# A change to a kernel

A Trainium2 kernel in raw Bass. Each change is traced through the code before it is run; then its result is given, and at the end why.

## The inputs

From the reference program:

~~~python
kernel_name = 'mk_adaln_ffn_d1_seqx_r2_6d4edf'
~~~

The reference program's inputs, by name, type and shape:

~~~text
x: float32 [2, 2048, 512]
cond_64: float32 [2, 64]
mask_BxS_bf1: bool [2, 2048]
L0_cond_g_norm: float32 [512]
L0_cond_Wq: float32 [512, 1024]
L0_cond_Wkv: float32 [512, 128]
L0_cond_q_scale: float32 [64]
L0_cond_k_scale: float32 [64]
L0_cond_null_attn_bias: float32 [16]
L0_cond_w0: float32 [1, 512]
L0_cond_b0: float32 [512]
L0_cond_g0: float32 [512]
L0_cond_w1: float32 [512, 512]
L0_cond_b1: float32 [512]
L0_cond_g1: float32 [512]
L0_cond_w2: float32 [512, 16]
L0_cond_b2: float32 [16]
L0_cond_Wout: float32 [1024, 512]
L0_cond_g_out: float32 [512]
L0_ffn_packed_weight: int32 [65536]
L0_ffn_weight_scale: float32 [1]
L0_ffn_bias: float32 [512]
~~~

## The kernel

This version passes the check below. Parts that the changes do not touch are left out, as marked.

~~~python
from contextlib import ExitStack
import concourse.bass as bass
from concourse import mybir
from concourse.alu_op_type import AluOpType as ALU
F32 = mybir.dt.float32
F16 = mybir.dt.float16
BF16 = mybir.dt.bfloat16
I32 = mybir.dt.int32
U8 = mybir.dt.uint8
ACT = mybir.ActivationFunctionType
AX = mybir.AxisListType
P = 128
B = 2
S = 2048
D = 512
H = 16
DH = 64
KC = D // P
NT = S // P
# ... lines 20 to 26 left out
EPS = 1e-5
WSCALE = 64.0
UNIT = 64.0
# ... lines 30 to 32 left out
LEAD = 256
TABW = LEAD + S
# ... lines 35 to 43 left out
WORK = 16912
# ... lines 45 to 61 left out
def skewed(eng, n, stages, tail=None, after_first=None):
    top = max(lag for _, lag in stages)
    top += top % 2
    def step(s, known):
        for stage, lag in tail if tail and known and s >= n else stages:
            if not known or 0 <= s - lag < n:
                yield stage, lag
    for s in range(top):
        for stage, lag in step(s, True):
            stage(s - lag, (s - lag) % 2)
        if s == 0 and after_first:
            after_first()
    with eng.Fori(0, (n - top) // 2) as i:
        for u in range(2):
            for stage, lag in step(0, False):
                stage(i * 2 + (top + u - lag), (u - lag) % 2)
# ... lines 78 to 83 stand in the diff
    with ExitStack() as ctx:
        def sb(name, shape, dt):
            return ctx.enter_context(nc.sbuf_tensor(name, shape, dt))
        def sem(name):
            return ctx.enter_context(nc.semaphore(name))
        ps = ctx.enter_context(nc.psum_tensor("ps", [P, 8, 512], F32))
        ident = sb("ident", [P, P], F32)
        ident16 = sb("ident16", [P, P], F16)
        identb = sb("identb", [P, P], BF16)
        flip = sb("flip", [P, P], F32)
        flip16 = sb("flip16", [P, P], F16)
        pos = sb("pos", [P, NT], F32)
        ones_h = sb("ones_h", [H, P], F32)
        minus_half = sb("minus_half", [P, H + 1], F32)
        wq = sb("wq", [P, 2, KC, H * DH], F16)
# ... lines 99 to 105 stand in the diff
        dequant = sb("dequant", [P, 1], F32)
        qs_b = sb("qs_b", [P, DH], F32)
        qk_scale = sb("qk_scale", [P, DH], F32)
        null_v = sb("null_v", [P, VW], F32)
        null_shift = sb("null_shift", [P, H], F32)
        mask8 = sb("mask8", [P, B * NT], U8)
# ... lines 112 to 119 left out
        work = sb("work", [P, WORK], F32)
        cursor = [0]
        def carve(region, *shape):
            n = 1
            for s in shape:
                n *= s
            a = region[:, cursor[0]:cursor[0] + n]
            cursor[0] += n
            if len(shape) == 2:
                return a.rearrange("p (a b) -> p a b", a=shape[0])
            if len(shape) == 3:
                return a.rearrange("p (a b c) -> p a b c", a=shape[0], b=shape[1])
            return a
# ... lines 133 to 159 left out
        mv = sb("mv", [P, 2, 2], F32)
        ve = sb("ve", [P, 2, 1], F32)
        rstd = sb("rstd", [P, 2, 1], F32)
# ... lines 163 to 176 left out
        yq = carve(work, 2, D // 2).bitcast(BF16)
        yT = carve(work, 2, D // 2).bitcast(BF16).rearrange("p u (c r) -> p u c r", c=KC)
        xb = carve(work, 2, D)
        assert cursor[0] <= 11328
        cursor[0] = 11328
        o_fin = carve(work, 2, D)
        assert cursor[0] <= WORK - 4 * D
        amax = sb("amax", [P, 1], F32)
        amx = sb("amx", [P, 2, 1], F32)
        arec = sb("arec", [P, 1], F32)
        ascale = sb("ascale", [P, 1], F32)
        rowscale = sb("rowscale", [P, NT], F32)
        flat = qo[:, :, :].rearrange("p h s -> p (h s)")
        cursor[0] = 0
# ... lines 191 to 198 stand in the diff
        bias_t = carve(flat, TABW)[0:H, :]
        nk_b, nk_w, nk_n = (carve(flat, DH) for _ in range(3))
        assert cursor[0] <= H * S // 2
        cursor[0] = 11328 - 7 * D
        packed_sb = carve(work, D).bitcast(I32)
        tern_i = carve(work, KC, D).bitcast(I32)
        tern = carve(work, KC, D // 2).bitcast(BF16)
        cursor[0] = 0
        wq_in = carve(work, KC * H * DH)
        wout_in = [carve(work, KC * D), None]
# ... lines 209 to 222 stand in the diff
        nb_b = sb("nb_b", [P, H], F32)
        ws_b = sb("ws_b", [P, 1], F32)
        qk_abs = sb("qk_abs", [P, 1], F32)
        bmax = sb("bmax", [H, 1], F32)
        bmax2 = sb("bmax2", [H, 1], F32)
        shift = sb("shift", [H, 1], F32)
        diag = sb("diag", [H, H], F32)
# ... lines 230 to 237 stand in the diff
        setup_chain, null_done, null_rs, wn_prod, wn_sum, rest_chain, rest_done = (sem(n) for n in (
# ... lines 239 to 246 stand in the diff
        b_st, b_mv, b_ve, b_rstd, b_xn, b_xT, b_xTh, b_xTl, b_proj, b_qc, b_sq, b_ss, b_ssm, b_rinv = (
            sem(n) for n in ("b_st", "b_mv", "b_ve", "b_rstd", "b_xn", "b_xT", "b_xTh", "b_xTl",
                             "b_proj", "b_qc", "b_sq", "b_ss", "b_ssm", "b_rinv"))
        ones_set = sem("ones_set")
        b_qn, b_kn, b_v, b_hi, b_lo, b_turned, b_ca, b_cd, b_snd, b_pn = (sem(n) for n in (
            "b_qn", "b_kn", "b_v", "b_hi", "b_lo", "b_turned", "b_ca", "b_cd", "b_snd", "b_pn"))
        tab_ld, scored, biased, expd, pv_done, summed, null_ready, o_low, o_added, o_den, o_rec, o_stored = (
            sem(n) for n in ("tab_ld", "scored", "biased", "expd", "pv_done", "summed", "null_ready", "o_low",
                             "o_added", "o_den", "o_rec", "o_stored"))
        low_dve, low_pool, b_vh, b_snp = (sem(n) for n in ("low_dve", "low_pool", "b_vh", "b_snp"))
        c_high, c_low, c_T, c_Tc, c_z, c_st, c_mv, c_ve, c_rstd, c_zn, c_y, c_am, c_amx, c_rec, c_as, c_rs = (
            sem(n) for n in ("c_high", "c_low", "c_T", "c_Tc", "c_z", "c_st", "c_mv", "c_ve", "c_rstd", "c_zn",
                             "c_y", "c_am", "c_amx", "c_rec", "c_as", "c_rs"))
        c_y1, c_y2, c_yq, c_yT, c_yTc, c_f, c_xb, c_fin = (sem(n) for n in (
            "c_y1", "c_y2", "c_yq", "c_yT", "c_yTc", "c_f", "c_xb", "c_fin"))
        CB = 2 * NU
# ... lines 263 to 287 stand in the diff
            sp.dma_start(wkv_in, Wkv.rearrange("(c p) n -> p c n", p=P)).then_inc(ld_proj, 16)
            sp.dma_start(null_v[:, 0:DH], bc(cond[1, :])).then_inc(ld_proj, 16)
            sp.dma_start(mask8[:, :], mask.rearrange("b (t p) -> p (b t)", p=P),
                         allow_slow_non_contiguous=True).then_inc(ld_mask, 16)
            for n in range(2):
                sp.dma_start(wout_in[n].rearrange("p (c n) -> p c n", c=KC),
                             Wout[n * D:(n + 1) * D, :].rearrange("(c p) n -> p c n", p=P)).then_inc(ld_out, 16)
            sp.dma_start(gout_b[:, :], bc(g_out)).then_inc(ld_out, 16)
            sp.dma_start(fbias_b[:, :], bc(f_bias)).then_inc(ld_out, 16)
            with sp.Fori(0, B) as b:
                def load_x(t, u):
                    sp.wait_ge(b_xn, NT * b + t + 1)
                    alone(sp)
                    sp.dma_start(x_in[:, u, :], x[b, bass.ds(t * P, P), :]).then_inc(x_ld[u], 16)
                skewed(sp, NT, [(load_x, 0)])
                sp.wait_ge(table_stored, 16)
                with sp.Fori(0, HP) as hp:
                    for i in BLOCKS:
                        k = UNITS.index((i, 4 * i + 3))
                        sp.wait_ge(biased, (b * HP + hp - 1) * NU + k + 1 + CB)
                        sp.wait_ge(tab_ld, 16 * ((b * HP + hp) * NB + turn(i)) + 16)
                        alone(sp)
                        src = bass.AP(table.tensor, hp * (2 * TABW) + 1 + P + 512 * i, [[1, P], [TABW, 2], [1, 512]])
                        sp.dma_start(tab[:, :, 512 * i:512 * i + 512], src).then_inc(tab_ld, 16)
                sp.wait_ge(expd, (b + 1) * HP * NU)
                alone(sp)
                def reload_x(t, u):
                    sp.wait_ge(c_xb, NT * b + t + 1)
                    alone(sp)
                    sp.dma_start(x_re[:, u, :], x[b, bass.ds((NT - 1 - t) * P, P), :]).then_inc(c_xr[u], 16)
# ... lines 318 to 324 stand in the diff
            pool.affine_select(out=ident[:, :], in_=ident[:, :], compare_op=ALU.not_equal, fill=1.0,
                               base=0, pattern=[[-1, P]], channel_multiplier=1).then_inc(consts, 1)
            pool.memset(flip[:, :], 0.0).then_inc(consts, 1)
            pool.wait_ge(consts, 3)
            pool.affine_select(out=flip[:, :], in_=flip[:, :], compare_op=ALU.not_equal, fill=1.0,
                               base=1 - P, pattern=[[1, P]], channel_multiplier=1).then_inc(consts, 1)
            pool.wait_ge(consts, 4)
            pool.tensor_copy(flip16[:, :], flip[:, :]).then_inc(consts, 1)
            pool.tensor_copy(ident16[:, :], ident[:, :]).then_inc(consts, 1)
            pool.tensor_copy(identb[:, :], ident[:, :]).then_inc(consts, 1)
            pool.iota(pos[:, :], pattern=[[P, NT]], base=0, channel_multiplier=1,
# ... lines 336 to 375 stand in the diff
                pool.tensor_tensor(to, src, gain.to_broadcast([P, KC, src.shape[2]]), ALU.mult
                                   ).then_inc(rest_chain, 1)
            pool.wait_ge(rest_chain, 3)
            pool.tensor_copy(w_rest[:, 0, :, :], w_gained).then_inc(rest_chain, 1)
            pool.wait_ge(rest_chain, 4)
            pool.tensor_tensor(w_rest[:, 1, :, :], w_gained, w_rest[:, 0, :, :], ALU.subtract
                               ).then_inc(rest_done, 1)
            with pool.Fori(0, B) as b:
                def b_power(t, u):
                    pool.wait_ge(b_ve, NT * b + t + 1)
                    pool.tensor_tensor(rstd[:, u, :], ve[:, u, :], minus_half[:, 0:1],
                                       ALU.pow).then_inc(b_rstd, 1)
# ... lines 388 to 413 left out
                def o_lows(t, u):
                    tile = t * -1 + (NT - 1)
                    pool.wait_ge(c_high, NT * b + t + 1)
                    pool.tensor_tensor(o_hl[:, u, 1, :].rearrange("p (h d) -> p h d", d=DH),
                                       o_all[:, :, bass.ds(tile, 1), :].squeeze(2),
                                       o_hl[:, u, 0, :].rearrange("p (h d) -> p h d", d=DH), ALU.subtract
                                       ).then_inc(c_low, 1)
                def c_power(t, u):
                    pool.wait_ge(c_ve, NT * b + t + 1)
                    pool.tensor_tensor(rstd[:, u, :], ve[:, u, :], minus_half[:, 0:1],
                                       ALU.pow).then_inc(c_rstd, 1)
                def c_gain(t, u):
                    pool.wait_ge(c_zn, NT * b + t + 1 + 2)
                    pool.wait_ge(c_y1, NT * b + t + 1)
                    pool.tensor_tensor(y[:, u, :], zn, gout_b[:, :], ALU.mult).then_inc(c_y, 1)
                def c_resid(t, u):
                    pool.wait_ge(c_xr[u], 8 * (NT * b + t - u) + 16)
                    pool.wait_ge(c_fin, NT * b + t + 1)
                    pool.tensor_tensor(xb[:, u, :], x_re[:, u, :], fbias_b[:, :], ALU.add).then_inc(c_xb, 1)
# ... lines 433 to 478 stand in the diff
                def b_xt(t, u):
                    g = NT * b + t
                    act.wait_ge(b_xT, g + 1 + 2)
                    act.wait_ge(b_proj, 3 * g + 3)
                    act.copy(xT[:, u, 0, :, :], ps[:, 0, :].rearrange("p (c r) -> p c r", c=KC)
                             ).then_inc(b_xTh, 1)
                def b_q(t, u):
                    g = NT * b + t
                    act.wait_ge(b_v, g + 1)
                    act.wait_ge(b_qn, g + 1)
                    act.wait_ge(b_snp, g + 1)
                    for n, w in enumerate((512, 512, REST)):
                        act.wait_ge(b_proj, 3 * g + n + 1 + 6)
                        act.copy(q_sb[:, u, 512 * n:512 * n + w], ps[:, 1 + n, 0:w]).then_inc(b_qc, 1)
# ... lines 493 to 524 left out
                def null_part(hp, i):
                    m = (b * HP + hp) * NB + turn(i)
                    act.wait_ge(o_added, 3 * m + 3)
                    for t in range(8):
                        last = act.activation(null_tmp[:, i % 2, t, :], null_v[:, :], ACT.Copy,
                                              scale=p_null[:, 4 * i + t // 2, bass.ds(2 * hp + t % 2, 1)])
                    last.then_inc(null_ready, 1)
                def store_o(hp, i):
# ... lines 533 to 535 left out
                    for t in range(8):
                        last = act.activation(o_all[:, bass.ds(2 * hp + t % 2, 1), 4 * i + t // 2, :].squeeze(1),
# ... lines 538 to 561 left out
                def c_turn(t, u):
                    g = NT * b + t
                    for a in range(2):
                        act.wait_ge(c_T, g + 1 + 2)
                        act.wait_ge(c_z, g + 1)
                        act.copy(oT[:, u, a, :, :],
                                 ps[:, a, :].bitcast(F16).rearrange("p (c r) -> p c r", r=P)).then_inc(c_Tc, 1)
                def c_yturn(t, u):
# ... lines 570 to 572 left out
                    act.copy(yT[:, u, :, :], ps[:, 4, 0:256].bitcast(BF16).rearrange("p (c r) -> p c r", c=KC)
                             ).then_inc(c_yTc, 1)
                def store(t, u):
                    act.wait_ge(c_fin, NT * b + t + 1 + 2)
                    act.dma_start(out[b, bass.ds((NT - 1 - t) * P, P), :], o_fin[:, u, :]).then_inc(c_out[u], 16)
                skewed(act, NT, [(o_highs, 0), (c_turn, 1), (c_yturn, 5), (store, 8)], after_first=store_last)
            for u in range(2):
# ... lines 580 to 675 stand in the diff
            dve.wait_ge(bias_chain, 2)
            dve.scalar_tensor_tensor(out=bmax[:, :], in0=qk_abs[0:H, :], scalar=8.0, in1=bmax2[:, :],
                                     op0=ALU.mult, op1=ALU.add).then_inc(bias_chain, 1)
            dve.wait_ge(bias_chain, 3)
            dve.tensor_scalar(shift[:, :], bmax[:, :], -1.0, HEADROOM, ALU.mult, ALU.add).then_inc(bias_chain, 1)
            dve.wait_ge(bias_chain, 4)
            dve.tensor_scalar(diag[:, :], ident[0:H, 0:H], shift[:, 0:1], None, ALU.mult).then_inc(bias_chain, 1)
            dve.tensor_scalar(bias_t[:, LEAD:TABW], bias_t[:, LEAD:TABW], shift[:, 0:1], None, ALU.add
                              ).then_inc(bias_done, 1)
            dve.wait_ge(shift_mm, 1)
            dve.tensor_tensor(null_shift[:, :], ps[:, 7, 0:H], nb_b[:, :], ALU.add).then_inc(null_shift_ok, 1)
            dve.wait_ge(ld_mask, 16)
            dve.tensor_scalar(maskf[:, :], mask8[:, :], 1.0 / WSCALE, None, ALU.mult).then_inc(setup_chain, 1)
            with dve.Fori(0, B) as b:
# ... lines 690 to 760 left out
                def bias(hp, k):
# ... lines 762 to 836 left out
                def c_quant(t, u):
# ... lines 838 to 853 left out
                    dve.tensor_scalar(y2, y1, -128.0, ROUND, ALU.max, ALU.add).then_inc(c_y2, 1)
                    dve.wait_ge(c_y2, g + 1)
                    dve.wait_ge(c_yT, g + 1)
                    dve.tensor_scalar(yq[:, u, :], y2, ROUND, None, ALU.subtract).then_inc(c_yq, 1)
                def c_final(t, u):
                    g = NT * b + t
                    dve.wait_ge(c_f, g + 1 + 2)
                    dve.wait_ge(c_xb, g + 1 + 2)
                    dve.wait_ge(c_rs, g + 1)
                    dve.wait_ge(c_out[u], 8 * (g - u) + 16)
                    dve.scalar_tensor_tensor(out=o_fin[:, u, :], in0=ps[:, 5 + u, :],
                                             scalar=rowscale[:, bass.ds(t, 1)], in1=xb[:, u, :],
                                             op0=ALU.mult, op1=ALU.add).then_inc(c_fin, 1)
# ... lines 867 to 913 stand in the diff
                    g = NT * b + t
                    pe.wait_ge(b_xn, g + 1 + 2)
                    pe.wait_ge(b_xTl, g + 1)
                    for c in range(KC):
                        last = pe.transpose(ps[:, 0, c * P:(c + 1) * P], xn[:, u, c * P:(c + 1) * P],
                                            ident[:, :])
                    last.then_inc(b_xT, 1)
                def b_project(t, u):
                    g = NT * b + t
                    pe.wait_ge(b_xTl, g + 1 + 1)
                    for n, w in enumerate((512, 512, REST)):
                        pe.wait_ge(b_qc, 3 * g + n + 1)
                        for k, (rows, cols) in enumerate(PASSES):
                            for c in range(KC):
                                right = wq[:, cols, c, 512 * n:512 * n + w] if n < 2 else w_rest[:, cols, c, :]
                                last = pe.matmul(ps[:, 1 + n, 0:w], xT[:, u, rows, c, :], right,
# ... lines 930 to 949 left out
                def score(hp, k):
# ... lines 951 to 956 left out
                    for e in range(2):
                        last = pe.matmul(ps[:, 2 * (k % 2) + e, c0:512], kT[:, 1, j * P:(j + 1) * P],
                                         qT[:, 2 * hp + e, 512 * i + c0:512 * i + 512], start=False, stop=True)
                    last.then_inc(scored, 1)
                def weigh(hp, k, q):
# ... lines 962 to 971 left out
                    for part, parts in enumerate((high, low)):
# ... lines 973 to 976 left out
                        for t in tiles:
                            s, e = t // 2, t % 2
                            last = pe.matmul(
# ... lines 980 to 1001 left out
                def c_turn(t, u):
# ... lines 1003 to 1005 left out
                    for a in range(2):
                        for c in range(2 * KC):
                            last = pe.transpose(ps[:, a, :].bitcast(F16)[:, c * P:(c + 1) * P],
                                                o_hl[:, u, a, c * P:(c + 1) * P], ident16[:, :])
                    last.then_inc(c_T, 1)
                def c_project(t, u):
# ... lines 1012 to 1014 left out
                    for k, (rows, cols) in enumerate(PASSES):
                        for c in range(2 * KC):
                            last = pe.matmul(ps[:, 2 + u, :], oT[:, u, rows, c, :], wout[:, cols, c, :],
                                             start=k == c == 0, stop=k == len(PASSES) - 1 and c == 2 * KC - 1)
                    last.then_inc(c_z, 1)
                def c_turn_y(t, u):
# ... lines 1021 to 1023 left out
                    for c in range(KC):
                        last = pe.transpose(ps[:, 4, 0:256].bitcast(BF16)[:, c * P:(c + 1) * P],
                                            yq[:, u, c * P:(c + 1) * P], identb[:, :])
                    last.then_inc(c_yT, 1)
                def c_ternary(t, u):
# ... lines 1029 to 1031 left out
                    for c in range(KC):
                        last = pe.matmul(ps[:, 5 + u, :], yT[:, u, c, :], ternT[:, c, :], start=c == 0,
# ... lines 1034 to 1056 left out
~~~

## The check

Each version is built for the chip and then run in the instruction-level simulator with its race detector on. The run must end, and the outputs must be finite and agree with the reference within bounds. A version can fail by a data race, a semaphore race, a deadlock, NaN or inf, wrong values, a read of memory that it has not written, or a refusal by the build. The simulator fills memory that was never written with NaN and refuses most reads of bytes that still belong to an earlier tile.

## Change 1, to the kernel above

~~~diff
--- before.py
+++ after.py
@@ -78,6 +78,14 @@
     for s in range(n, n + top):
         for stage, lag in step(s, True):
             stage(s - lag, (s - lag) % 2)
+def since(eng, semaphore, count):
+    if count > 0:
+        eng.wait_ge(semaphore, count)
+def pipeline(n, stages):
+    for s in range(n + max(lag for _, lag in stages)):
+        for stage, lag in stages:
+            if 0 <= s - lag < n:
+                stage(s - lag)
 def build(nc, x, cond, mask, g_norm, Wq, Wkv, q_scale, k_scale, null_bias, w0, b0, g0, w1, b1, g1,
           w2, b2, Wout, g_out, packed, w_scale, f_bias, out):
     table = nc.dram_tensor("bias_table", (H, TABW), F32, kind="Internal").ap()
@@ -99,7 +107,7 @@
         w_rest = sb("w_rest", [P, 2, KC, REST], F16)
         wout = sb("wout", [P, 2, 2 * KC, D], F16)
         gn = sb("gn", [P, KC], F32)
-        gn_piece = sb("gn_piece", [P, NT], F32)
+        gn_w = sb("gn_w", [P, KC], F32)
         ternT = sb("ternT", [P, KC, D], BF16)
         gout_b = sb("gout_b", [P, D], F32)
         fbias_b = sb("fbias_b", [P, D], F32)
@@ -191,8 +199,9 @@
         w1_sb = carve(flat, KC, D)
         w2_sb = carve(flat, KC, H)
         w0_b, b0_b, g0_b, b1_b, g1_b = (carve(flat, D) for _ in range(5))
-        hid = carve(flat, 2, 2, D)
-        hid_n = carve(flat, 2, D)
+        hid_e = carve(flat, 2, 2, D + 1)
+        hid = hid_e[:, :, :, 0:D]
+        hid_q = carve(flat, 2, D // 2 + 1).bitcast(BF16)
         hid_g = carve(flat, 2, 2, D)
         hid_s = carve(flat, 2, 2, D)
         hidT = carve(flat, 2, 2, D).rearrange("p l u (c r) -> p l u c r", c=KC)
@@ -209,14 +218,14 @@
         assert cursor[0] <= 11328 - 7 * D
         cursor[0] = 11328
         wout_in[1] = carve(work, KC * D)
-        null_prod = carve(work, 2, H * DH // KC)
+        null_prod = carve(work, H * DH)
         wkv_in = carve(work, KC, 2 * DH)
         w_null = carve(work, NT * H // KC)
         w_gained = carve(work, KC, REST)
         assert cursor[0] <= WORK - 2 * D
-        m_stats = sb("m_stats", [P, 2, 6], F32)
-        m_mv = sb("m_mv", [P, 2, 2, 2], F32)
-        m_ve = sb("m_ve", [P, 2, 2, 1], F32)
+        v_mean = sb("v_mean", [P, 3], F32)
+        w_mean = sb("w_mean", [P, KC], F32)
+        m_var = sb("m_var", [P, 2, 2, 1], F32)
         m_rstd = sb("m_rstd", [P, 2, 2, 1], F32)
         b2_c = sb("b2_c", [H, 1], F32)
         nb_c = sb("nb_c", [H, 1], F32)
@@ -230,8 +239,8 @@
         nk_ss = sb("nk_ss", [P, 1], F32)
         nk_sm = sb("nk_sm", [P, 1], F32)
         nk_r = sb("nk_r", [P, 1], F32)
-        ld_mlp, ld_mlp_w, ld_gain, ld_tern, ld_proj, ld_out, ld_mask = (sem(n) for n in (
-            "ld_mlp", "ld_mlp_w", "ld_gain", "ld_tern", "ld_proj", "ld_out", "ld_mask"))
+        ld_in, ld_w1, ld_mid, ld_w2, ld_small, ld_gain, ld_tern, ld_proj, ld_out, ld_mask = (sem(n) for n in (
+            "ld_in", "ld_w1", "ld_mid", "ld_w2", "ld_small", "ld_gain", "ld_tern", "ld_proj", "ld_out", "ld_mask"))
         consts = sem("consts")
         tern_chain, tern_ready, tern_turned, tern_copied = (sem(n) for n in (
             "tern_chain", "tern_ready", "tern_turned", "tern_copied"))
@@ -239,8 +248,9 @@
             "setup_chain", "null_done", "null_rs", "wn_prod", "wn_sum", "rest_chain", "rest_done"))
         w_gain, wq_high, wq_low, wo_high, wo_low = (sem(n) for n in (
             "w_gain", "wq_high", "wq_low", "wo_high", "wo_low"))
-        M = [{n: sem(f"m{l}_{n}") for n in ("h", "st", "mv", "ve", "rstd", "n", "g", "s", "T", "Tc", "mm")}
+        M = [{n: sem(f"m{l}_{n}") for n in ("h", "q", "rstd", "g", "s", "T", "Tc", "mm")}
              for l in range(2)]
+        centre, w_sums, w_centred = (sem(n) for n in ("centre", "w_sums", "w_centred"))
         bias_row, bias_chain, bias_done, shift_mm, null_shift_ok, table_stored = (sem(n) for n in (
             "bias_row", "bias_chain", "bias_done", "shift_mm", "null_shift_ok", "table_stored"))
         x_ld, c_xr, c_out = ([sem(f"{n}{u}") for u in range(2)] for n in ("x_ld", "c_xr", "c_out"))
@@ -263,25 +273,26 @@
         passed = sem("passed")
         def alone(eng):
             eng.sem_inc(passed, 1)
-        WQ_PIECE = KC * H * DH // NT
-        WO_PIECE = KC * D // NT
-        wq_parts = wq[:, :, :, :].rearrange("p a c n -> p a (c n)")
-        wo_parts = wout[:, :, :, :].rearrange("p a (z c) n -> p a z (c n)", z=2)
+        SPLIT_Q = {5 + 3 * c: c for c in range(KC)}
+        SPLIT_O = {6 + 3 * c: c for c in range(KC)}
         block = ctx.enter_context(nc.Block())
         @block.sync
         def _(sp):
             sp.sem_inc(tab_ld, 16)
             def bc(a):
                 return a.partition_broadcast(P)
+            for dst, src in ((w0_b, w0[0, :]), (b0_b, b0), (g0_b, g0)):
+                sp.dma_start(dst, bc(src)).then_inc(ld_in, 16)
+            sp.dma_start(w1_sb, w1.rearrange("(c p) n -> p c n", p=P)).then_inc(ld_w1, 16)
+            for dst, src in ((b1_b, b1), (g1_b, g1)):
+                sp.dma_start(dst, bc(src)).then_inc(ld_mid, 16)
             sp.dma_start(packed_sb, packed.rearrange("(p n) -> p n", n=D)).then_inc(ld_tern, 16)
-            for dst, src in ((w0_b, w0[0, :]), (b0_b, b0), (g0_b, g0), (b1_b, b1), (g1_b, g1),
-                             (nb_b[:, :], null_bias), (qs_b[:, :], q_scale), (qk_scale[:, :], k_scale),
+            sp.dma_start(w2_sb, w2.rearrange("(c p) n -> p c n", p=P)).then_inc(ld_w2, 16)
+            for dst, src in ((nb_b[:, :], null_bias), (qs_b[:, :], q_scale), (qk_scale[:, :], k_scale),
                              (nk_b, cond[0, :]), (ws_b[:, :], w_scale)):
-                sp.dma_start(dst, bc(src)).then_inc(ld_mlp, 16)
-            sp.dma_start(b2_c[:, :], b2.rearrange("(p o) -> p o", o=1)).then_inc(ld_mlp, 16)
-            sp.dma_start(nb_c[:, :], null_bias.rearrange("(p o) -> p o", o=1)).then_inc(ld_mlp, 16)
-            sp.dma_start(w1_sb, w1.rearrange("(c p) n -> p c n", p=P)).then_inc(ld_mlp_w, 16)
-            sp.dma_start(w2_sb, w2.rearrange("(c p) n -> p c n", p=P)).then_inc(ld_mlp_w, 16)
+                sp.dma_start(dst, bc(src)).then_inc(ld_small, 16)
+            sp.dma_start(b2_c[:, :], b2.rearrange("(p o) -> p o", o=1)).then_inc(ld_small, 16)
+            sp.dma_start(nb_c[:, :], null_bias.rearrange("(p o) -> p o", o=1)).then_inc(ld_small, 16)
             sp.dma_start(gn[:, :], g_norm.rearrange("(c p) -> p c", p=P),
                          allow_slow_non_contiguous=True).then_inc(ld_gain, 16)
             sp.dma_start(wq_in.rearrange("p (c n) -> p c n", c=KC), Wq.rearrange("(c p) n -> p c n", p=P)).then_inc(ld_proj, 16)
@@ -318,7 +329,7 @@
                 skewed(sp, NT, [(reload_x, 0)])
         @block.gpsimd
         def _(pool):
-            for s, n in ((M[0]["g"], 1), (M[1]["g"], 1), (b_lo, 4), (c_y, 1), (c_xb, 2)):
+            for s, n in ((b_lo, 4), (c_y, 1), (c_xb, 2)):
                 pool.sem_inc(s, n)
             pool.memset(ident[:, :], 0.0).then_inc(consts, 1)
             pool.wait_ge(consts, 1)
@@ -336,40 +347,47 @@
                       allow_small_or_imprecise_dtypes=True).then_inc(consts, 1)
             pool.memset(ones_h[:, :], 1.0).then_inc(consts, 1)
             pool.memset(minus_half[:, :], -0.5).then_inc(consts, 1)
+            pool.memset(hid_e[:, :, :, D:D + 1], (EPS * D) ** 0.5).then_inc(consts, 1)
             pool.memset(bias_t[:, 0:LEAD], MASKED).then_inc(consts, 1)
             pool.memset(null_v[:, DH:VW], 1.0).then_inc(consts, 1)
-            pool.wait_ge(consts, 12)
-            pool.wait_ge(null_done, 1)
-            pool.tensor_tensor(nk_r[:, :], nk_sm[:, :], minus_half[:, 0:1], ALU.pow).then_inc(null_rs, 1)
-            def m_power(layer):
-                def f(t, u):
-                    s = M[layer]
-                    pool.wait_ge(s["ve"], t + 1)
-                    pool.wait_ge(s["n"], t + 1)
-                    pool.tensor_tensor(m_rstd[:, layer, u, :], m_ve[:, layer, u, :], minus_half[:, 0:1],
-                                       ALU.pow).then_inc(s["rstd"], 1)
-                return f
+            pool.wait_ge(consts, 13)
             def m_gain(layer):
-                def f(t, u):
-                    s = M[layer]
-                    pool.wait_ge(s["n"], t + 1 + 2)
-                    pool.wait_ge(s["s"], t + 1)
-                    pool.tensor_tensor(hid_g[:, layer, u, :], hid_n[:, layer, :], (g0_b, g1_b)[layer],
+                def f(t):
+                    s, u = M[layer], t % 2
+                    if layer == 0:
+                        since(pool, ld_in, 16 * 3)
+                    else:
+                        since(pool, ld_mid, 16 * 2)
+                    pool.wait_ge(s["h"], t + 1)
+                    since(pool, s["s"], t - 1)
+                    pool.tensor_tensor(hid_g[:, layer, u, :], hid[:, layer, u, :], (g0_b, g1_b)[layer],
                                        ALU.mult).then_inc(s["g"], 1)
                 return f
-            def null_weigh(t, u):
+            def m_power(layer):
+                def f(t):
+                    s, u = M[layer], t % 2
+                    pool.wait_ge(s["q"], t + 1)
+                    since(pool, s["s"], t - 1)
+                    pool.tensor_tensor(m_rstd[:, layer, u, :], m_var[:, layer, u, :], minus_half[:, 0:1], ALU.pow
+                                       ).then_inc(s["rstd"], 1)
+                return f
+            def null_weigh(t):
+                if t == 2:
+                    pool.wait_ge(null_done, 1)
+                    pool.tensor_tensor(nk_r[:, :], nk_sm[:, :], minus_half[:, 0:1], ALU.pow).then_inc(null_rs, 1)
+                if t not in SPLIT_Q:
+                    return
+                c = SPLIT_Q[t]
                 pool.wait_ge(ld_proj, 16 * 3)
                 pool.wait_ge(setup_chain, 5)
-                pool.wait_ge(wn_sum, t + 1)
-                pool.tensor_tensor(null_prod[:, u, :].rearrange("p (h d) -> p h d", d=DH),
-                                   wq_in[:, bass.ds(t * WQ_PIECE, WQ_PIECE)].rearrange("p (h d) -> p h d", d=DH),
-                                   nk_n.unsqueeze(1).to_broadcast([P, WQ_PIECE // DH, DH]), ALU.mult
-                                   ).then_inc(wn_prod, 1)
-            pool.wait_ge(ld_mlp, 16 * 12)
-            skewed(pool, NT, [(m_power(0), 0), (m_gain(0), 1), (m_power(1), 5), (m_gain(1), 6), (null_weigh, 7)])
-            pool.wait_ge(wn_sum, NT + 2)
+                since(pool, wn_sum, c)
+                pool.tensor_tensor(null_prod.rearrange("p (h d) -> p h d", d=DH),
+                                   wq_in[:, c * H * DH:(c + 1) * H * DH].rearrange("p (h d) -> p h d", d=DH),
+                                   nk_n.unsqueeze(1).to_broadcast([P, H, DH]), ALU.mult).then_inc(wn_prod, 1)
+            pipeline(NT, [(m_gain(0), 0), (null_weigh, 0), (m_power(0), 0), (m_gain(1), 2), (m_power(1), 2)])
+            pool.wait_ge(wn_sum, KC)
             pool.wait_ge(w_gain, 1)
-            gain = gn_piece[:, :].rearrange("p (c n) -> p c n", c=KC)[:, :, 0:1]
+            gain = gn_w[:, :].unsqueeze(2)
             for to, src in ((w_gained[:, :, 0:DH], wkv_in[:, :, 0:DH]),
                             (w_gained[:, :, DH:DH + H], w_null.rearrange("p (c h) -> p c h", c=KC)),
                             (w_gained[:, :, DH + H:REST], wkv_in[:, :, DH:2 * DH])):
@@ -433,46 +451,60 @@
                 skewed(pool, NT, [(c_power, 3), (o_lows, 0), (c_gain, 3), (c_resid, 6)])
         @block.scalar
         def _(act):
-            act.wait_ge(consts, 12)
+            act.wait_ge(consts, 13)
+            act.wait_ge(w_sums, 2)
+            for c in range(KC):
+                act.activation(w1_sb[:, c, :], w1_sb[:, c, :], ACT.Identity, bias=w_mean[:, c:c + 1]
+                               ).then_inc(w_centred, 1)
+            def m_square(layer):
+                def f(t):
+                    s, u = M[layer], t % 2
+                    act.wait_ge(s["h"], t + 1)
+                    since(act, s["rstd"], t - 1)
+                    since(act, s["q"], t)
+                    act.activation(hid_q[:, layer, 0:D + 1], hid_e[:, layer, u, :], ACT.Square, scale=D ** -0.5,
+                                   accum_out=m_var[:, layer, u, :]).then_inc(s["q"], 1)
+                return f
             def m_silu(layer):
-                def f(t, u):
-                    s = M[layer]
-                    act.wait_ge(s["g"], t + 1 + 1)
-                    act.wait_ge(s["T"], t + 1)
-                    act.activation(hid_s[:, layer, u, :], hid_g[:, layer, u, :], ACT.Silu).then_inc(s["s"], 1)
+                def f(t):
+                    s, u = M[layer], t % 2
+                    act.wait_ge(s["g"], t + 1)
+                    act.wait_ge(s["rstd"], t + 1)
+                    since(act, s["T"], t - 1)
+                    act.activation(hid_s[:, layer, u, :], hid_g[:, layer, u, :], ACT.Silu,
+                                   scale=m_rstd[:, layer, u, :]).then_inc(s["s"], 1)
                 return f
             def m_copy(layer):
-                def f(t, u):
-                    s = M[layer]
-                    act.wait_ge(s["T"], t + 1 + 2)
-                    act.wait_ge(s["mm"], t + 1)
+                def f(t):
+                    s, u = M[layer], t % 2
+                    act.wait_ge(s["T"], t + 1)
+                    since(act, s["mm"], t - 1)
                     act.copy(hidT[:, layer, u, :, :], ps[:, layer, :].rearrange("p (c r) -> p c r", c=KC)
                              ).then_inc(s["Tc"], 1)
                 return f
-            def w_high(t, u):
-                act.wait_ge(ld_proj, 16 * 3)
-                act.activation(wq_parts[:, 0, bass.ds(t * WQ_PIECE, WQ_PIECE)],
-                               wq_in[:, bass.ds(t * WQ_PIECE, WQ_PIECE)], ACT.Copy,
-                               scale=gn_piece[:, bass.ds(t, 1)]).then_inc(wq_high, 1)
-                act.wait_ge(ld_out, 16 * 4)
-                for n in range(2):
-                    act.activation(wo_parts[:, 0, n, bass.ds(t * WO_PIECE, WO_PIECE)],
-                                   wout_in[n][:, bass.ds(t * WO_PIECE, WO_PIECE)], ACT.Copy,
-                                   scale=WSCALE).then_inc(wo_high, 1)
+            def w_high(t):
+                if t in SPLIT_Q:
+                    c = SPLIT_Q[t]
+                    act.wait_ge(w_gain, 1)
+                    act.wait_ge(ld_proj, 16 * 3)
+                    act.activation(wq[:, 0, c, :], wq_in[:, c * H * DH:(c + 1) * H * DH], ACT.Copy,
+                                   scale=gn_w[:, c:c + 1]).then_inc(wq_high, 1)
+                if t in SPLIT_O:
+                    c = SPLIT_O[t]
+                    act.wait_ge(ld_out, 16 * 4)
+                    for n in range(2):
+                        act.activation(wout[:, 0, n * KC + c, :], wout_in[n][:, c * D:(c + 1) * D], ACT.Copy,
+                                       scale=WSCALE).then_inc(wo_high, 1)
             for s in c_out:
                 act.sem_inc(s, 16)
-            act.sem_inc(M[0]["s"], 2)
-            act.sem_inc(M[1]["s"], 2)
-            act.sem_inc(M[0]["Tc"], 1)
-            act.sem_inc(M[1]["Tc"], 1)
             act.sem_inc(b_qc, 3)
             act.sem_inc(b_ca, 1)
             act.sem_inc(b_pn, 2)
             act.sem_inc(o_stored, 2)
             act.sem_inc(c_Tc, 1)
             act.sem_inc(c_yTc, 1)
-            act.wait_ge(w_gain, 1)
-            skewed(act, NT, [(m_copy(0), 3), (m_copy(1), 8), (m_silu(0), 2), (m_silu(1), 7), (w_high, 6)])
+            pipeline(NT, [(m_silu(1), 3), (m_silu(0), 1), (m_square(0), 0), (m_square(1), 2), (m_copy(1), 3),
+                          (m_copy(0), 1), (w_high, 0)])
             act.wait_ge(bias_done, 1)
             act.dma_start(table, bias_t).then_inc(table_stored, 16)
             with act.Fori(0, B) as b:
@@ -580,96 +612,104 @@
                 act.wait_ge(c_out[u], 16 * (B * NT // 2) + 16)
         @block.vector
         def _(dve):
-            for s, n in ((M[0]["n"], 2), (M[1]["n"], 2), (b_xn, 2), (b_v, 2), (b_qn, 2), (b_ss, 1),
+            for s, n in ((b_xn, 2), (b_v, 2), (b_qn, 2), (b_ss, 1),
                          (b_cd, 1), (b_xTl, 1), (b_snd, 1), (biased, CB), (o_added, 6), (c_y1, 2), (c_fin, 2),
-                         (c_zn, 2), (c_yq, 1), (M[1]["h"], 2), (bias_row, 2), (b_snp, 2), (wn_sum, 2)):
+                         (c_zn, 2), (c_yq, 1), (b_snp, 2)):
                 dve.sem_inc(s, n)
-            dve.wait_ge(ld_tern, 16)
-            for s in range(KC):
-                dve.tensor_scalar(tern_i[:, s, :], packed_sb, 2 * s, 3, ALU.logical_shift_right,
-                                  ALU.bitwise_and).then_inc(tern_chain, 1)
-            dve.wait_ge(tern_chain, KC)
-            dve.tensor_scalar(tern, tern_i, 1.0, None, ALU.subtract).then_inc(tern_ready, 1)
-            dve.wait_ge(ld_mlp, 16 * 12)
-            dve.tensor_tensor(qk_scale[:, :], qk_scale[:, :], qs_b[:, :], ALU.mult).then_inc(setup_chain, 1)
-            dve.tensor_tensor(nk_w, nk_b, nk_b, ALU.mult).then_inc(setup_chain, 1)
-            dve.wait_ge(setup_chain, 2)
-            dve.tensor_reduce(qk_abs[:, :], qk_scale[:, :], AX.X, ALU.max, apply_absolute_value=True
-                              ).then_inc(setup_chain, 1)
-            dve.tensor_reduce(nk_ss[:, :], nk_w, AX.X, ALU.add).then_inc(setup_chain, 1)
-            dve.wait_ge(setup_chain, 4)
-            dve.tensor_scalar(nk_sm[:, :], nk_ss[:, :], 1e-24, UNIT ** -2, ALU.max, ALU.mult
-                              ).then_inc(null_done, 1)
-            dve.wait_ge(consts, 12)
-            dve.wait_ge(null_rs, 1)
-            dve.scalar_tensor_tensor(out=nk_n, in0=nk_b, scalar=nk_r[:, 0:1],
-                                     in1=qk_scale[:, :], op0=ALU.mult, op1=ALU.mult).then_inc(setup_chain, 1)
-            dve.wait_ge(tern_turned, 1)
-            for k in range(2):
-                dve.tensor_copy(ternT[:, 2 * k:2 * k + 2, :],
-                                ps[:, 4 + k, :].bitcast(BF16).rearrange("p (c n) -> p c n", c=2)
-                                ).then_inc(tern_copied, 1)
-            dve.tensor_scalar(dequant[:, :], ws_b[:, :], 1.0 / 127.0, None, ALU.mult).then_inc(setup_chain, 1)
-            dve.wait_ge(ld_gain, 16)
-            dve.tensor_scalar(gn_piece[:, :].rearrange("p (c n) -> p c n", c=KC),
-                              gn[:, :].unsqueeze(2).to_broadcast([P, KC, NT // KC]), WSCALE, None, ALU.mult
-                              ).then_inc(w_gain, 1)
-            def w_low(t, u):
-                dve.wait_ge(w_gain, 1)
-                dve.wait_ge(ld_proj, 16 * 3)
-                dve.wait_ge(ld_out, 16 * 4)
-                dve.wait_ge(wq_high, t + 1)
-                dve.scalar_tensor_tensor(out=wq_parts[:, 1, bass.ds(t * WQ_PIECE, WQ_PIECE)],
-                                         in0=wq_in[:, bass.ds(t * WQ_PIECE, WQ_PIECE)],
-                                         scalar=gn_piece[:, bass.ds(t, 1)],
-                                         in1=wq_parts[:, 0, bass.ds(t * WQ_PIECE, WQ_PIECE)],
-                                         op0=ALU.mult, op1=ALU.subtract).then_inc(wq_low, 1)
-                dve.wait_ge(wo_high, 2 * t + 2)
-                for n in range(2):
-                    dve.scalar_tensor_tensor(out=wo_parts[:, 1, n, bass.ds(t * WO_PIECE, WO_PIECE)],
-                                             in0=wout_in[n][:, bass.ds(t * WO_PIECE, WO_PIECE)],
-                                             scalar=WSCALE,
-                                             in1=wo_parts[:, 0, n, bass.ds(t * WO_PIECE, WO_PIECE)],
-                                             op0=ALU.mult, op1=ALU.subtract).then_inc(wo_low, 1)
-            def null_sum(t, u):
-                dve.wait_ge(wn_prod, t + 1)
-                dve.tensor_reduce(w_null[:, bass.ds(t * (WQ_PIECE // DH), WQ_PIECE // DH)],
-                                  null_prod[:, u, :].rearrange("p (h d) -> p h d", d=DH), AX.X, ALU.add
-                                  ).then_inc(wn_sum, 1)
+            def centred(vector, k):
+                dve.tensor_reduce(v_mean[:, k:k + 1], vector, AX.X, ALU.add).then_inc(centre, 1)
+                dve.wait_ge(centre, 3 * k + 1)
+                dve.tensor_scalar(v_mean[:, k:k + 1], v_mean[:, k:k + 1], -1.0 / D, None, ALU.mult).then_inc(centre, 1)
+                dve.wait_ge(centre, 3 * k + 2)
+                dve.tensor_scalar(vector, vector, v_mean[:, k:k + 1], None, ALU.add).then_inc(centre, 1)
+            dve.wait_ge(ld_in, 16 * 3)
+            centred(w0_b, 0)
+            centred(b0_b, 1)
+            dve.wait_ge(centre, 6)
+            dve.wait_ge(consts, 13)
+            def w1_means():
+                dve.wait_ge(ld_w1, 16)
+                dve.tensor_reduce(w_mean[:, :], w1_sb, AX.X, ALU.add).then_inc(w_sums, 1)
+                dve.wait_ge(w_sums, 1)
+                dve.tensor_scalar(w_mean[:, :], w_mean[:, :], -1.0 / D, None, ALU.mult).then_inc(w_sums, 1)
+            def ternary_weights():
+                dve.wait_ge(ld_tern, 16)
+                for s in range(KC):
+                    dve.tensor_scalar(tern_i[:, s, :], packed_sb, 2 * s, 3, ALU.logical_shift_right,
+                                      ALU.bitwise_and).then_inc(tern_chain, 1)
+                dve.wait_ge(tern_chain, KC)
+                dve.tensor_scalar(tern, tern_i, 1.0, None, ALU.subtract).then_inc(tern_ready, 1)
+            def small_setup():
+                dve.wait_ge(ld_small, 16 * 7)
+                dve.tensor_tensor(qk_scale[:, :], qk_scale[:, :], qs_b[:, :], ALU.mult).then_inc(setup_chain, 1)
+                dve.tensor_tensor(nk_w, nk_b, nk_b, ALU.mult).then_inc(setup_chain, 1)
+                dve.wait_ge(setup_chain, 2)
+                dve.tensor_reduce(qk_abs[:, :], qk_scale[:, :], AX.X, ALU.max, apply_absolute_value=True
+                                  ).then_inc(setup_chain, 1)
+                dve.tensor_reduce(nk_ss[:, :], nk_w, AX.X, ALU.add).then_inc(setup_chain, 1)
+                dve.wait_ge(setup_chain, 4)
+                dve.tensor_scalar(nk_sm[:, :], nk_ss[:, :], 1e-24, UNIT ** -2, ALU.max, ALU.mult
+                                  ).then_inc(null_done, 1)
+            def null_key():
+                dve.wait_ge(null_rs, 1)
+                dve.scalar_tensor_tensor(out=nk_n, in0=nk_b, scalar=nk_r[:, 0:1],
+                                         in1=qk_scale[:, :], op0=ALU.mult, op1=ALU.mult).then_inc(setup_chain, 1)
+                dve.tensor_scalar(dequant[:, :], ws_b[:, :], 1.0 / 127.0, None, ALU.mult).then_inc(setup_chain, 1)
+                dve.wait_ge(ld_gain, 16)
+                dve.tensor_scalar(gn_w[:, :], gn[:, :], WSCALE, None, ALU.mult).then_inc(w_gain, 1)
+                dve.wait_ge(tern_turned, 1)
+                for k in range(2):
+                    dve.tensor_copy(ternT[:, 2 * k:2 * k + 2, :],
+                                    ps[:, 4 + k, :].bitcast(BF16).rearrange("p (c n) -> p c n", c=2)
+                                    ).then_inc(tern_copied, 1)
+            def second_vector():
+                dve.wait_ge(ld_mid, 16 * 2)
+                centred(b1_b, 2)
+                dve.wait_ge(centre, 9)
+            def w_low(t):
+                if t in SPLIT_Q:
+                    c = SPLIT_Q[t]
+                    dve.wait_ge(w_gain, 1)
+                    dve.wait_ge(ld_proj, 16 * 3)
+                    dve.wait_ge(wq_high, c + 1)
+                    dve.scalar_tensor_tensor(out=wq[:, 1, c, :], in0=wq_in[:, c * H * DH:(c + 1) * H * DH],
+                                             scalar=gn_w[:, c:c + 1], in1=wq[:, 0, c, :],
+                                             op0=ALU.mult, op1=ALU.subtract).then_inc(wq_low, 1)
+                if t in SPLIT_O:
+                    c = SPLIT_O[t]
+                    dve.wait_ge(ld_out, 16 * 4)
+                    dve.wait_ge(wo_high, 2 * c + 2)
+                    for n in range(2):
+                        dve.scalar_tensor_tensor(out=wout[:, 1, n * KC + c, :], in0=wout_in[n][:, c * D:(c + 1) * D],
+                                                 scalar=WSCALE, in1=wout[:, 0, n * KC + c, :],
+                                                 op0=ALU.mult, op1=ALU.subtract).then_inc(wo_low, 1)
+            def null_sum(t):
+                if t in SPLIT_Q:
+                    c = SPLIT_Q[t]
+                    dve.wait_ge(wn_prod, c + 1)
+                    dve.tensor_reduce(w_null[:, c * H:(c + 1) * H], null_prod.rearrange("p (h d) -> p h d", d=DH),
+                                      AX.X, ALU.add).then_inc(wn_sum, 1)
             def m_hidden(layer):
-                def f(t, u):
-                    s = M[layer]
+                def f(t):
+                    s, u = M[layer], t % 2
+                    since(dve, s["g"], t - 1)
+                    since(dve, s["q"], t - 1)
                     if layer == 0:
-                        dve.scalar_tensor_tensor(out=hid[:, 0, u, :], in0=w0_b,
-                                                 scalar=pos[:, bass.ds(t, 1)], in1=b0_b,
+                        dve.scalar_tensor_tensor(out=hid[:, 0, u, :], in0=w0_b, scalar=pos[:, t:t + 1], in1=b0_b,
                                                  op0=ALU.mult, op1=ALU.add).then_inc(s["h"], 1)
-                        dve.wait_ge(s["h"], t + 1)
                     else:
-                        dve.wait_ge(M[0]["mm"], t + 1 + 2)
+                        dve.wait_ge(M[0]["mm"], t + 1)
                         dve.tensor_tensor(hid[:, 1, u, :], ps[:, 2 + u, :], b1_b, ALU.add).then_inc(s["h"], 1)
-                        dve.wait_ge(s["h"], t + 1 + 2)
-                    dve.bn_stats(m_stats[:, layer, :], hid[:, layer, u, :]).then_inc(s["st"], 1)
-                    dve.wait_ge(s["st"], t + 1)
-                    alone(dve)
-                    dve.bn_aggr(m_mv[:, layer, u, :], m_stats[:, layer, :]).then_inc(s["mv"], 1)
-                    dve.wait_ge(s["mv"], t + 1)
-                    dve.tensor_scalar(m_ve[:, layer, u, :], m_mv[:, layer, u, 1:2], EPS, None, ALU.add
-                                      ).then_inc(s["ve"], 1)
                 return f
-            def m_norm(layer):
-                def f(t, u):
-                    s = M[layer]
-                    dve.wait_ge(s["rstd"], t + 1)
-                    dve.wait_ge(s["g"], t + 1)
-                    dve.tensor_scalar(hid_n[:, layer, :], hid[:, layer, u, :], m_mv[:, layer, u, 0:1],
-                                      m_rstd[:, layer, u, :], ALU.subtract, ALU.mult).then_inc(s["n"], 1)
-                return f
-            def m_bias(t, u):
-                dve.wait_ge(M[1]["mm"], t + 1 + 2)
-                dve.tensor_scalar(bias_t[:, bass.ds(t * P + LEAD, P)], ps[0:H, 4 + u, 0:P], b2_c[:, 0:1], None,
-                                  ALU.add).then_inc(bias_row, 1)
-            skewed(dve, NT, [(m_norm(0), 1), (m_norm(1), 6), (m_hidden(0), 0), (m_hidden(1), 5), (m_bias, 10), (w_low, 7), (null_sum, 8)])
-            dve.wait_ge(bias_row, NT + 2)
+            def m_bias(t):
+                dve.wait_ge(M[1]["mm"], t + 1)
+                dve.tensor_scalar(bias_t[:, t * P + LEAD:(t + 1) * P + LEAD], ps[0:H, 4 + t % 2, 0:P], b2_c[:, 0:1],
+                                  None, ALU.add).then_inc(bias_row, 1)
+            def m_setup(t):
+                if t < 4:
+                    (w1_means, second_vector, lambda: (ternary_weights(), small_setup()), null_key)[t]()
+            pipeline(NT, [(m_bias, 4), (m_hidden(0), 0), (m_setup, 0), (m_hidden(1), 2), (w_low, 0), (null_sum, 0)])
+            dve.wait_ge(bias_row, NT)
             dve.tensor_reduce(bmax[:, :], bias_t[:, LEAD:TABW], AX.X, ALU.max).then_inc(bias_chain, 1)
             dve.wait_ge(bias_chain, 1)
             dve.tensor_tensor(bmax2[:, :], bmax[:, :], nb_c[:, :], ALU.max).then_inc(bias_chain, 1)
@@ -867,47 +907,55 @@
                 skewed(dve, NT, [(c_stat, 3), (c_final, 7), (c_quant, 4), (c_norm, 3)])
         @block.tensor
         def _(pe):
-            for s, n in ((M[0]["T"], 2), (M[1]["T"], 2), (M[0]["mm"], 2), (M[1]["mm"], 2), (b_xT, 2),
+            for s, n in ((b_xT, 2),
                          (b_proj, 6), (b_turned, 2), (pv_done, RING), (c_T, 2), (c_z, 2), (c_yT, 2), (c_f, 2)):
                 pe.sem_inc(s, n)
-            pe.wait_ge(consts, 12)
-            pe.wait_ge(tern_ready, 1)
-            for c in range(KC):
-                for s in range(KC):
-                    dst = ps[:, 4 + c // 2, :].bitcast(BF16)[:, (c % 2) * D + s * P:(c % 2) * D + (s + 1) * P]
-                    last = pe.transpose(dst, tern[:, s, c * P:(c + 1) * P], identb[:, :])
-            last.then_inc(tern_turned, 1)
+            pe.wait_ge(consts, 13)
             def m_turn(layer):
-                def f(t, u):
-                    s = M[layer]
-                    pe.wait_ge(s["s"], t + 1 + 2)
-                    pe.wait_ge(s["Tc"], t + 1)
+                def f(t):
+                    s, u = M[layer], t % 2
+                    pe.wait_ge(s["s"], t + 1)
+                    since(pe, s["Tc"], t)
                     for c in range(KC):
                         last = pe.transpose(ps[:, layer, c * P:(c + 1) * P],
                                             hid_s[:, layer, u, c * P:(c + 1) * P], ident[:, :])
                     last.then_inc(s["T"], 1)
                 return f
-            def m_first(t, u):
-                pe.wait_ge(M[0]["Tc"], t + 1 + 1)
-                pe.wait_ge(M[1]["h"], t + 1)
+            def m_first(t):
+                u = t % 2
+                if t == 0:
+                    pe.wait_ge(w_centred, KC)
+                pe.wait_ge(M[0]["Tc"], t + 1)
+                since(pe, M[1]["h"], t - 1)
                 for c in range(KC):
                     last = pe.matmul(ps[:, 2 + u, :], hidT[:, 0, u, c, :], w1_sb[:, c, :], start=c == 0,
                                      stop=c == KC - 1)
                 last.then_inc(M[0]["mm"], 1)
-            def m_second(t, u):
-                pe.wait_ge(M[1]["Tc"], t + 1 + 1)
-                pe.wait_ge(bias_row, t + 1)
+            def m_ternary(t):
+                if t == 2:
+                    pe.wait_ge(tern_ready, 1)
+                    for c in range(KC):
+                        for s in range(KC):
+                            at = (c % 2) * D + s * P
+                            last = pe.transpose(ps[:, 4 + c // 2, :].bitcast(BF16)[:, at:at + P],
+                                                tern[:, s, c * P:(c + 1) * P], identb[:, :])
+                    last.then_inc(tern_turned, 1)
+            def m_second(t):
+                u = t % 2
+                if t == 0:
+                    pe.wait_ge(tern_copied, 2)
+                    pe.wait_ge(ld_w2, 16)
+                pe.wait_ge(M[1]["Tc"], t + 1)
+                since(pe, bias_row, t - 1)
                 for c in range(KC):
                     last = pe.matmul(ps[0:H, 4 + u, 0:P], w2_sb[:, c, :], hidT[:, 1, u, c, :], start=c == 0,
                                      stop=c == KC - 1)
                 last.then_inc(M[1]["mm"], 1)
-            pe.wait_ge(tern_copied, 2)
-            pe.wait_ge(ld_mlp_w, 16 * 2)
-            skewed(pe, NT, [(m_turn(0), 3), (m_turn(1), 8), (m_second, 9), (m_first, 4)])
+            pipeline(NT, [(m_first, 2), (m_turn(1), 3), (m_turn(0), 1), (m_ternary, 0), (m_second, 3)])
             pe.wait_ge(bias_chain, 5)
             pe.matmul(ps[:, 7, 0:H], ones_h[:, :], diag[:, :], start=True, stop=True).then_inc(shift_mm, 1)
-            pe.wait_ge(wq_low, NT)
-            pe.wait_ge(wo_low, 2 * NT)
+            pe.wait_ge(wq_low, KC)
+            pe.wait_ge(wo_low, 2 * KC)
             pe.wait_ge(rest_done, 1)
             with pe.Fori(0, B) as b:
                 def b_turn_x(t, u):
~~~

### Trace

1. Hunks in order.
- Helpers `since` and `pipeline` (unrolled).
- `gn_piece` becomes `gn_w` [P,4].
- `hid_e` gains a column D, and `hid_q` replaces `hid_n`.
- `null_prod` grows to 1024 words. `v_mean`, `w_mean` and `m_var` replace the statistics tiles.
- Load semaphores are split. `M` loses st/mv/ve/n and gains q, and `centre`, `w_sums`, `w_centred` are new.
- SP reorders its loads.
- Pool: a new memset, `consts` 13, `m_gain` before `m_power`, whole-chunk null products.
- ACT: centres `w1_sb`, squares with `accum_out`, silu with a scale.
- DVE: centring, setup spread over trips 0 to 3, weight splits at selected trips.
- PE: new order and counts. All priming of M, `bias_row` and `wn_sum` is dropped.

2. Space. `hid_e` is 4*513 = 2052 words and `hid_q` is 514, against 2048 + 1024, so `flat` shrinks. In `work`, from 11328: `wout_in[1]` 2048 reaches 13376, `null_prod` 1024 reaches 14400, `wkv_in` 512 reaches 14912, `w_null` 64 reaches 14976. `w_gained` with REST = 64+16+64 = 144 adds 576 and reaches 15552, against 16912-1024 = 15888. The assert holds.

3. Is `consts` 13 reached with everything included? ident 2, flip 2, three copies make 7, iota 8, ones 9, minus_half 10, `hid_e` column 11, `bias_t` 12, `null_v` 13. DVE, ACT, PE and pool all wait 13. Column D of each of the four slots is written once, and `hid` covers only 0:D, so it survives.

4. Loads. `ld_in` 48 covers w0, b0, g0; `ld_mid` 32 covers b1, g1. `ld_small` 16*7 covers five broadcasts plus `b2_c` and `nb_c`. `m_bias` reads `b2_c` on DVE from s=4, after `small_setup` at s=2 waited. `ld_w1` precedes the reduce and `ld_w2` precedes `m_second(0)`. No load is read on a partial count.

5. Does DVE read its own results without a wait? `centred(w0_b, 0)` waits `centre` 1 and 2; for b0 the waits are 4 and 5, then 6 before use; for b1 they are 7, 8, 9. `w_mean` waits `w_sums` 1 before scaling. The Trainium skill's VectorE page warns that the drain does not make such reads safe; each one here has its semaphore.

6. Is the arithmetic the same normalisation? `w0_b*pos + b0_b` with both vectors centred has zero mean over D. For layer 1, `w_mean` [P,4] is minus the row mean over n for each (p,c), ACT adds it as bias, and b1 is centred, so `hid @ w1 + b1` is centred. Square with scale D^-0.5 sums h^2/D, and column D gives (EPS*D)/D = EPS. Thus `m_var` is var+EPS in F32; only the unused `hid_q` is BF16. Silu(rstd * (hid*g)) equals the former value.

7. Slots with t=0,1,2, a middle trip and 15. `m_hidden(0)` at t=2 rewrites slot 0 after `g`>=1 and `q`>=1, both readers of trip 0. At t=7 it asks 6 and 6, which covers trip 5; at t=15 it asks 14, which covers trip 13. `hid_g` and `m_rstd` wait `s`>=t-1; `m_var` waits `rstd`>=t-1; `hid_s` waits `T`>=t-1; `hidT` waits `mm`>=t-1. `hid_q` has one slot per layer and waits `q`>=t. Counts now start at 0, which matches the removed priming.

8. PSUM. Banks 0 and 1 are single: transpose t waits `Tc`>=t. Banks 2 and 3: `m_first` waits `M[1]["h"]`>=t-1. Banks 4 and 5: `m_second` waits `bias_row`>=t-1, and its first trip waits `tern_copied` 2, so the ternary transposes have been read out. Afterwards PE has seen `Tc` 16 for both layers and `bias_chain` 5, which follows every DVE read of banks 2 to 5; the main loop starts on free banks.

9. Does a cycle form at the start? ACT waits `w_sums` 2, given by DVE s=0 after `m_hidden(0)(0)`. ACT s=0 squares; pool then gives `rstd` 1. ACT s=1 does silu0(0), square0(1), copy0(0) after PE's turn0(0). PE s=2: first(0) has `Tc` 1 and `w_centred` 4, then turn0(1), then ternary waits `tern_ready`. DVE s=2: hidden0(2) needs g,q>=1, then ternary and small setup run before hidden1(0) waits `mm` 1. Pool's trip 2 waits `null_done`, which comes from the same small setup. No loop.

10. s=3: DVE `null_key` waits `null_rs` (pool trip 2) and `tern_turned` (PE s=2, needing silu0(1), first in ACT s=2 for that trip). PE second(0), last in s=3, waits `tern_copied` and `Tc` of copy1(0); copy1(0) needs turn1(0), already ahead of second(0). silu1(0) needs gain1 and power1 from pool s=2, and square1(0) from ACT s=2. It proceeds.

11. Trip 5: SPLIT_Q keys are 5,8,11,14 and SPLIT_O keys 6,9,12,15, all below 16. `w_low(5)` waits `wq_high` 1 from ACT, whose s=5 needs h0 6 and h1 4, both issued earlier by DVE in s=5. `null_sum` waits `wn_prod` 1; pool's product needs gain0(5) first, also available. Last trips: `wq_low` 4, `wo_low` 8, `wn_sum` 4 match the final waits. In the drain, s=19 gives `m_bias(15)` with `mm` 16 from PE s=18, so `bias_row` reaches 16.

12. Null product: chunk c covers 1024 columns, all 16 heads, summed to `w_null[:, 16c:16c+16]`, matching "p (c h)". `null_prod` is one buffer: product c waits `wn_sum`>=c. `nk_n` is the fifth `setup_chain` increment, and pool waits 5. `gn_w` is written before `w_gain`, and ACT, DVE and pool wait on it.

13. Could the next phase overwrite shifted `w_gained`? Some placements are left out. `x_in` can load early, and the assert bound leaves the last 2*D words of `work` free of setup tiles. `b_power` follows `rest_done` on pool, and normalising a tile needs its result. DVE has waited for `wn_prod` 4, for ACT's high parts and for `bias_row` 16, which follows its own low parts, so `wq_in` and `wout_in` are finished with.

14. Forecast: nothing open remains. The riskiest new access is the slot rewrite of `hid` under two readers, closed by `since(dve, s["g"], t - 1)` with `since(dve, s["q"], t - 1)`. Remaining doubt is a builder rule on the BF16 square output or the omitted placements.

Verdict before the run: it passes the check (chance of passing: 86 in 100).

### Result

The version passed the check. It also gave the right result on a Trainium2 chip.

## Why change 1 passed

A near version deadlocked:

~~~text
DeadlockException: Deadlock detected!
simulate(): machine quiescent with 8 timeline(s) still parked — deadlock:
  The program has branches, so an instruction said to be still to come may never run.
  Core 0: PE is stuck at I-5634 (EventSemaphore, just after kernel.py:956): wq_low (Sem124) is 4 and must be >= 16. Everything found on this core that adds to it has run; DVE I-3312 (TensorScalarPtr, kernel.py:675) is the last in program order.
  Core 0: DVE is stuck at I-3396 (TensorTensor, kernel.py:750): b_xTh (Sem164) is 0 and must be >= 1. ACT I-1447 (TensorCopy, kernel.py:515) would add 1, but comes 2 instructions after I-17027, where ACT is stuck; 7 more instructions would add to it.
[cut]
~~~

From that version to this one:

~~~diff
--- before.py
+++ after.py
@@ -955,6 +955,6 @@
             pe.wait_ge(bias_chain, 5)
             pe.matmul(ps[:, 7, 0:H], ones_h[:, :], diag[:, :], start=True, stop=True).then_inc(shift_mm, 1)
-            pe.wait_ge(wq_low, NT)
-            pe.wait_ge(wo_low, 2 * NT)
+            pe.wait_ge(wq_low, KC)
+            pe.wait_ge(wo_low, 2 * KC)
             pe.wait_ge(rest_done, 1)
             with pe.Fori(0, B) as b:
~~~

The easiest place to break was the final handshake from the weight split to the projections. The old `w_low` ran on all 16 trips. The new one acts only on `SPLIT_Q` trips 5, 8, 11, 14 and `SPLIT_O` trips 6, 9, 12, 15. It therefore adds 4 to `wq_low` and, with two halves per trip, 8 to `wo_low`. The same change removes all priming of the setup pipeline. `pe.wait_ge(wq_low, KC)` and `pe.wait_ge(wo_low, 2 * KC)` ask for 4 and 8, which are also the totals, so they still cover every low half.

The near version kept `NT` there. Its message shows PE at I-5634 with `wq_low` at 4 and 16 required, after everything that adds to it had run. The next wait would have asked `wo_low` for 32 against 8; PE never reached it (not run). DVE at I-3396 waits for `b_xTh` behind ACT at I-17027. That is likely a consequence, since PE never enters its main loop; ACT's own wait is not printed.

The deciding rule comes from the code, and the message confirms it: a wait above the sum of all increments never ends.

The trace in hindsight. The forecast was right. Step 11 decided it: four keys in each map, all below 16, give `wq_low` 4, `wo_low` 8 and `wn_sum` 4, equal to the final waits. That is exactly where the near version stopped. Steps 9 and 10 order the first trips correctly, and step 7's slot counts recount correctly for trips 2, 7 and 15.

Step 13 rests partly on left-out lines, since the placement of `x_in` and its neighbours is not printed. The pass settles for the checker both that placement and the builder's acceptance of the BF16 square output with its F32 sum. The separate chip run gave the right result.

To carry over. When a pipeline stage goes from acting on every trip to acting on selected trips, recount the increments of each semaphore it raises and compare them with every wait on it, including those on other engines after the pipeline ends.
